# A change to a kernel

A Trainium2 kernel in raw Bass. Each change is traced through the code before it is run; then its result is given, and at the end why.

## The inputs

From the reference program:

~~~python
kernel_name = 'mk_flamingo_gated_d2_seqx_r8_045f1e'
~~~

The reference program's inputs, by name, type and shape:

~~~text
x: float32 [4, 256, 256]
ctx_1024: float32 [4, 1601, 128]
g_xattn: float32 [2]
g_ffn: float32 [2]
L0_xattn_Wq: float32 [256, 256]
L0_xattn_bq: float32 [256]
L0_xattn_Wk: float32 [128, 256]
L0_xattn_bk: float32 [256]
L0_xattn_Wv: float32 [128, 256]
L0_xattn_bv: float32 [256]
L0_xattn_Wkv_dca: float32 [128, 512]
L0_xattn_bkv_dca: float32 [512]
L0_xattn_qn_w: float32 [16]
L0_xattn_qn_b: float32 [16]
L0_xattn_kn_w: float32 [16]
L0_xattn_kn_b: float32 [16]
L0_xattn_kn_dca_w: float32 [16]
L0_xattn_kn_dca_b: float32 [16]
L0_xattn_Wo: float32 [256, 256]
L0_xattn_bo: float32 [256]
L0_ffn_gate_w: float32 [256, 32]
L0_ffn_w_gate: float32 [32, 256, 96]
L0_ffn_w_up: float32 [32, 256, 96]
L0_ffn_w_down: float32 [32, 96, 256]
L1_xattn_Wq: float32 [256, 2048]
L1_xattn_Wk: float32 [128, 2048]
L1_xattn_Wv: float32 [128, 2048]
L1_xattn_Wo: float32 [2048, 256]
L1_xattn_gq: float32 [128]
L1_xattn_gk: float32 [128]
L1_ffn_Wr: float32 [64, 256]
L1_ffn_router_bias: float32 [64]
L1_ffn_affinity: float32 [64, 4]
L1_ffn_te_W1: float32 [128, 256]
L1_ffn_te_b1: float32 [128]
L1_ffn_te_W2: float32 [4, 128]
L1_ffn_te_b2: float32 [4]
L1_ffn_Wg: float32 [64, 256, 64]
L1_ffn_Wu: float32 [64, 256, 64]
L1_ffn_Wd: float32 [64, 64, 256]
L1_ffn_Sg: float32 [2, 256, 256]
L1_ffn_Su: float32 [2, 256, 256]
L1_ffn_Sd: float32 [2, 256, 256]
~~~

## The kernel

This version passes the check below. Parts that the changes do not touch are left out, as marked.

~~~python
from contextlib import ExitStack
import numpy as np
import concourse.bass as bass
from concourse import mybir
F32 = mybir.dt.float32
F32R = mybir.dt.float32r
BF16 = mybir.dt.bfloat16
ALU = mybir.AluOpType
ACT = mybir.ActivationFunctionType
AX = mybir.AxisListType.X
P = 128
B, SQ, D = 4, 256, 256
KV, C = 1601, 128
NT = B * SQ // P
KD = D // P
TB = SQ // P
KT = -(-KV // P)
HALF = 512
# ... lines 19 to 23 left out
COL0 = [P * t for t in range(KT)] + [KMAIN]
HG = 4
# ... lines 26 to 31 stand in the diff
BANK1 = [t % 3 for t in range(KT - 1)] + [3]
KSQ = 7
E1, F1, TOP1, ND = 64, 64, 4, 4
NSH = 2
# ... lines 36 to 41 left out
def primed(count):
    return count + PRIME
class Steps:
    def __init__(self, eng, sem):
        self.eng, self.sem, self.n, self.i, self.per = eng, sem, 0, None, 0
    def did(self, ins):
        ins.then_inc(self.sem, 1)
        self.n += 1
    def wait(self):
        self.eng.wait_ge(self.sem, self.n if self.i is None else self.i * self.per + self.n)
    def do(self, ins):
        self.did(ins)
        self.wait()
    def enter(self, i, per):
        self.i, self.per, self.first = i, per, self.n
    def leave(self, rounds):
        assert self.n - self.first == self.per, (self.n - self.first, self.per)
        self.n = self.first + self.per * rounds
        self.i = None
def at(base, i, per, k):
    return base + k if i is None else i * per + (base + k)
PER0 = 43
def program(nc, a, out, stages=4):
    ctx = ExitStack()
    with ctx:
        def sem(name):
            return ctx.enter_context(nc.semaphore(name))
        def sb(name, shape, dt=F32, scope=ctx):
            return scope.enter_context(nc.sbuf_tensor("s_" + name, shape, dt))
        ps = ctx.enter_context(nc.psum_tensor("ps", [P, 8, 512], F32))
# ... lines 72 to 75 left out
        ones = sb("ones", [P, 8])
# ... lines 77 to 110 left out
        rq0 = sb("rq0", [P, 3, NT * H0], scope=sa)
        on0 = sb("on0", [P, 4 * HG, D0], scope=sa)
# ... lines 113 to 128 stand in the diff
        aff1 = sb("aff1", [ND, E1], scope=sc)
        te1 = sb("te1", [P, KD, P], scope=sc)
        teb1 = sb("teb1", [P, 1], scope=sc)
        te2 = sb("te2", [P, ND], scope=sc)
        teb2 = sb("teb2", [B, ND], scope=sc)
        xm = sb("xm", [P, KD * B], scope=sc)
        h1t = sb("h1t", [P, B], scope=sc)
        td = sb("td", [B, 4, ND], scope=sc)
        tdT = sb("tdT", [ND, B, P], scope=sc)
        rl = sb("rl", [P, NT, E1 + TOPS - TOP1], scope=sc)
        rr = sb("rr", [P, NT, E1 + TOPS - TOP1], scope=sc)
        re = sb("re", [P, NT, E1], scope=sc)
        rw = sb("rw", [P, NT, E1], scope=sc)
        m8 = sb("m8", [P, NT, TOPS], scope=sc)
# ... lines 143 to 150 stand in the diff
        wds = sb("wds", [P, 2, 2, D], F32R, scope=sc)
        xT = sb("xT", [P, 2, KD, NT * P], F32R, scope=sc)
        sg = sb("sg", [P, HALF], scope=sc)
        hh = sb("hh", [P, HALF], scope=sc)
        hw = sb("hw", [P, 2, HALF], scope=sc)
        hs = sb("hs", [P, 2, 2, HALF], F32R, scope=sc)
        sc.close()
# ... lines 158 to 175 left out
        wkv1 = sb("wkv1", [P, H1 * (C + D)], scope=sw)
        sw.close()
# ... lines 178 to 183 stand in the diff
            "x_loaded gates_loaded w0_loaded small0_loaded ctxT0_loaded "
            "router_loaded w1_loaded ctx1_loaded0 ctx1_loaded1 stored "
            "consts_made ident_made dve_steps act_steps pool_steps tanh_made "
            "ln_var ln_std ln_done ln_turned xnT_act xnT_dve "
            "q0_made q0_read q0_var q0_std qst_ready bound_sq bound_root bound0_ready "
            "qn_ready w0_centered q0_squared q0_scale misc_made misc_read k_squared k_sq_read k_var k_std k_normed "
            "hi_ready kst_ready vc_ready vg_ready scores0 probs0 pv0 o0_read "
# ... lines 191 to 197 stand in the diff
            "scores1 probs1 pv1 summed o1_read den_made den_read y1_made y1_added").split()}
        s = type("Sems", (), S)
        xf = a["x"].rearrange("b s d -> (b s) d").rearrange("(t p) d -> p t d", p=P)
        of = out.rearrange("b s d -> (b s) d").rearrange("(t p) d -> p t d", p=P)
        def act_turn(act, k):
            act.wait_ge(s.ln_var, k + 1)
            nc.scalar.activation(lnr[:], lnv[:], ACT.Sqrt).then_inc(s.ln_std, 1)
            for j in range(2):
                act.wait_ge(s.ln_turned, 16 * k + 8 * j + 4)
                nc.scalar.copy(xnT[:, 0, j * HALF:(j + 1) * HALF], ps[:, 2 * j, :]).then_inc(s.xnT_act, 1)
        def act_split(act, k):
# ... lines 209 to 223 stand in the diff
            return qq1[:, part, :].rearrange("p (h t n) -> p h t n", t=TB, n=P)[:, 4 * j:4 * j + 4, t, :]
        def rk_col(t, hp, j, r):
            return rk1[0:r, t, bass.ds(hp * 2 + j, 1)]
# ... lines 227 to 235 left out
        def pe_zero(pe):
            for j in range(4):
# ... lines 238 to 244 stand in the diff
                pe.wait_ge(s.w_split, loaded)
            for g in range(2):
# ... lines 247 to 271 stand in the diff
        MISC = [0, KT0 + 9, KT0 + 18, KT0 + 27]
        MISCB = KT0 + 36
        def misc(b, st, k, last=False):
            return b * MISCB + (MISC0 + MISC[st] + k - (KT0 if last and st else 0))
        def parts(ap):
            return ap.unsqueeze(2).to_broadcast([P, ap.shape[1], 2, D0])
# ... lines 278 to 280 left out
        def store(sp):
            halves = 2 if stages == 4 else 1
            n = NT // halves
            for half in range(halves):
                sp.wait_ge(s.x_updated, stages + half)
                sp.dma_start(of[:, half * n:(half + 1) * n, :], x[:, half * n:(half + 1) * n, :]).then_inc(s.stored, 16)
            sp.wait_ge(s.stored, 16 * halves)
        @block.sync
        def _(sp):
            for name in PRIMED:
                sp.sem_inc(S[name], PRIME)
            sp.dma_start(x[:], xf).then_inc(s.x_loaded, 16)
            for dst, src in ((wkv0[:], a["Wkv0"]), (wdca0[:], a["Wdca0"]), (bkv0[:], a["bkv0"]),
                             (wq0[:], a["L0_xattn_Wq"].rearrange("(k p) n -> p k n", p=P)), (bq0[:], a["bq0"])):
                sp.dma_start(dst, src).then_inc(s.w0_loaded, 16)
            sp.dma_start(ctxT0[:], a["ctxT"][0]).then_inc(s.ctxT0_loaded, 16)
            for dst, src in ((knwb[:], a["knwb"]), (qnw[:], a["qnw"]), (bnd[:], a["bnd"]), (bo0[:], a["bo0"]),
                             (wo0[:], a["L0_xattn_Wo"].rearrange("(k p) n -> p k n", p=P))):
                sp.dma_start(dst, src).then_inc(s.small0_loaded, 16)
            sp.dma_start(tg[:], a["gates"]).then_inc(s.gates_loaded, 16)
# ... lines 301 to 316 stand in the diff
                                 (rb1[:], a["rb1"]), (aff1[:], a["affT"]),
                                 (te1[:], a["te_W1T"].rearrange("(k p) n -> p k n", p=P)),
                                 (teb1[:], a["teb1"]), (te2[:], a["te_W2T"]), (teb2[:], a["teb2"])):
                    sp.dma_start(dst, src).then_inc(s.router_loaded, 16)
            if stages < 2:
# ... lines 322 to 338 stand in the diff
                if b == 0:
                    sp.wait_ge(s.wk_lo, 1)
                else:
                    sp.wait_ge(s.q1_turned, 4 * TB * b)
                sp.dma_start(stage[:, 0:KV], a["ctxT"][b]).then_inc(s.ctx1_loaded0, 16)
                st = stage[:, KV:].rearrange("p (t c) -> p t c", c=C)
                sp.dma_start(st[:, 0:KT - 1, :],
                             a["ctx_1024"][b, 0:P * (KT - 1), :].rearrange("(t p) c -> p t c", p=P)).then_inc(s.ctx1_loaded1, 16)
                sp.dma_start(st[0:ROWS1[-1], KT - 1, :], a["ctx_1024"][b, P * (KT - 1):KV, :]).then_inc(s.ctx1_loaded1, 16)
            if stages < 4:
                return store(sp)
            sp.wait_ge(s.x_updated, 3)
# ... lines 351 to 358 stand in the diff
                    n = slice(j * F1, (j + 1) * F1)
# ... lines 360 to 370 stand in the diff
            me = Steps(pool, s.pool_steps)
            g_ = nc.gpsimd
            me.do(g_.memset(ident[:], 0.0))
            g_.affine_select(out=ident[:], in_=ident[:], compare_op=ALU.not_equal, fill=1.0, base=0,
                             pattern=[[-1, P]], channel_multiplier=1).then_inc(s.ident_made, 1)
            me.did(g_.memset(ones[:], 1.0))
            me.do(g_.memset(vg[:], 1.0))
            for j in range(2):
                for t in (KT0 - 2, KT0 - 1):
                    me.did(g_.affine_select(out=vg[:, j, t], in_=vg[:, j, t], compare_op=ALU.is_gt, fill=0.0, base=ROWS0[t],
                                            pattern=[[0, HG], [0, 2 * D0]], channel_multiplier=-1))
# ... lines 382 to 385 left out
            def keys_hi(g, normed, kst_free):
# ... lines 387 to 393 left out
                g_.tensor_tensor(flat, flat, knwb[:, 1, :], ALU.add).then_inc(s.hi_ready, 1)
            def values_group(g, slot, pv, copied):
# ... lines 396 to 398 left out
                g_.tensor_tensor(vg[:, slot, :, :, 0:D0], vc[:, g], unit(vc[:, g]), ALU.mult).then_inc(s.vg_ready, 1)
            def take_values(g, read):
                pool.wait_ge(s.misc_read, primed(read))
                g_.tensor_tensor(vc[:, g], vx[:, g], unit(vx[:, g]), ALU.mult).then_inc(s.vc_ready, 1)
# ... lines 403 to 411 left out
            g_.tensor_tensor(q3, q3, qnw[:, 1, :].unsqueeze(1).to_broadcast([P, NT - TB, D]), ALU.add).then_inc(s.qn_ready, 1)
# ... lines 413 to 423 left out
            with pool.Fori(0, B - 1) as b:
# ... lines 425 to 427 left out
                me.leave(B - 1)
# ... lines 429 to 478 stand in the diff
            pool.wait_ge(s.wk_hi, 1)
            g_.tensor_tensor(wk1[:, 1, :], stage[:, 0:H1 * D1], wk1[:, 0, :].bitcast(F32), ALU.subtract).then_inc(s.wk_lo, 1)
            me.do(g_.memset(rk1[:], 1.0))
            g_.memset(acc1[:], 0.0).then_inc(s.sums_zeroed, 1)
            for tt in range(NT):
                pool.wait_ge(s.q1_scale, tt + 1)
# ... lines 485 to 499 stand in the diff
            act.wait_ge(s.gates_loaded, 16)
# ... lines 501 to 542 left out
            for j in range(4):
                nc.scalar.copy(xnT[:, j // 2, (j % 2) * HALF:(j % 2 + 1) * HALF], ps[:, j, :]).then_inc(s.cxT_act, 1)
            if stages < 2:
                return
            act_turn(act, 1)
# ... lines 548 to 555 stand in the diff
            act.wait_ge(s.w1_loaded, 16 * 7)
            nc.scalar.copy(wk1[:, 0, :], stage[:, 0:H1 * D1]).then_inc(s.wk_hi, 1)
            for b in range(B):
                act.wait_ge(s.ctx1_loaded0, 16 * (b + 1))
                act.wait_ge(s.scores1, primed(KT * 8 * b))
                nc.scalar.copy(ctxT1[:, 0, 0:KV], stage[:, 0:KV]).then_inc(s.ctxT_hi, 1)
# ... lines 562 to 564 left out
                nc.scalar.copy(ctx1[:, 0:KT - 1, :], st[:, 0:KT - 1, :]).then_inc(s.ctx_kept, 1)
                nc.scalar.copy(ctx1[0:ROWS1[-1], KT - 1, :], st[0:ROWS1[-1], KT - 1, :]).then_inc(s.ctx_kept, 1)
                def take_queries(tt, j):
# ... lines 568 to 572 left out
                    nc.scalar.copy(q1[:, 4 * j:4 * j + 4, :].rearrange("p h d -> p (h d)"), ps[:, 4 + j, :]).then_inc(s.q1_read, 1)
# ... lines 574 to 577 left out
                for q, u, n in key_tiles(b):
# ... lines 579 to 587 left out
                    if q % 2 == 1 and 4 <= u < 8:
                        j = u - 4
                        act.wait_ge(s.qq_made, 4 * tt + j + 1)
                        nc.scalar.copy(qq_out(0, j, q // 2), ps[:, 4 + j, :].rearrange("p (h n) -> p h n", h=4)).then_inc(s.qq_hi, 1)
# ... lines 592 to 597 left out
                nc.scalar.activation(rq1[0:1, 1, 0:1], ones[0:1, 0:1], ACT.Exp).then_inc(s.act_steps, 1)
                with act.Fori(0, H1 // 2) as hp:
                    k = KT * 8 * b
                    for t in range(KT):
                        act.wait_ge(s.scores1, primed(at(k, hp, KT, t + 1)))
                        act.wait_ge(s.pv1, primed(at(k, hp, KT, t - 2 if t >= 3 else t - 3)))
                        act.wait_ge(s.summed, primed(at(k, hp, KT, t - 2 if t >= 3 else t - 3)))
# ... lines 605 to 615 left out
            act.wait_ge(s.tl_shifted, 1)
# ... lines 617 to 626 stand in the diff
            pe.wait_ge(s.w0_centered, 1)
            def bank_free(m):
                pe.wait_ge(s.misc_read, primed(m - 1))
            def project(t, m, par, loaded):
                if t == 0:
                    pe.wait_ge(s.ctxT0_loaded, loaded)
# ... lines 633 to 745 left out
            pe.wait_ge(s.consts_made, 3)
            for t in range(NT):
                nc.tensor.matmul(ps[:, 7, t * E0:(t + 1) * E0], tri[:], selb[:, t, :], start=True, stop=False)
                ins = nc.tensor.matmul(ps[:, 7, t * E0:(t + 1) * E0], onesb[:], pre[:, t, :], start=False, stop=True)
            ins.then_inc(s.pos_made, 1)
            pe.wait_ge(s.w_ready, 1)
            for t in range(NT):
# ... lines 753 to 778 stand in the diff
            pe.wait_ge(s.w1_loaded, 16 * 7)
# ... lines 780 to 792 left out
            for b in range(B):
# ... lines 794 to 809 left out
                for q, u, n in key_tiles(b):
# ... lines 811 to 828 left out
                    product(ps[0:ROWS1[u], n % 4, :], ctx_cols(u),
                            lambda part: wk1[:, part, q * 512:(q + 1) * 512]).then_inc(s.k1_made, 1)
# ... lines 831 to 834 left out
                def scores1(hp, t):
                    if t < KT - 1:
                        pe.wait_ge(s.probs1, primed(hp * KT + (k0 + (t - 2 if t >= 3 else t - 3))))
                    product(ps[0:ROWS1[t], BANK1[t], :], ctx_cols(t),
                            lambda part: qq1[:, part, bass.ds(hp * (2 * SQ), 2 * SQ)]).then_inc(s.scores1, 1)
# ... lines 840 to 882 left out
            for t in range(NT):
                for k in range(KD):
                    nc.tensor.matmul(ps[:, 7, t * E1:(t + 1) * E1], xnT[:, k, t * P:(t + 1) * P], wr1[:, k, :],
                                     start=k == 0, stop=False)
                ins = nc.tensor.matmul(ps[:, 7, t * E1:(t + 1) * E1], tdT[:, t // TB, :], aff1[:], start=False, stop=True)
            ins.then_inc(s.logits_made, 1)
            pe.wait_ge(s.w_ready, 2)
            for t in range(NT):
# ... lines 891 to 926 stand in the diff
            me = Steps(dve, s.dve_steps)
            def statistics(tiles):
                for t in tiles:
                    me.did(v.bn_stats(bn[:, t, :], x[:, t, :]))
                me.wait()
                for t in tiles:
                    me.did(v.bn_aggr(mv[:, t, :], bn[:, t, :]))
            def norm(k):
# ... lines 935 to 938 left out
                for t in range(NT):
                    v.tensor_scalar(xn[:, t, :], x[:, t, :], mv[:, t, 0:1], lnv[:, t:t + 1],
                                    ALU.subtract, ALU.mult).then_inc(s.ln_done, 1)
                for j in range(2):
                    dve.wait_ge(s.ln_turned, 16 * k + 8 * (j + 1))
                    v.tensor_copy(xnT[:, 1, j * HALF:(j + 1) * HALF], ps[:, 2 * j + 1, :]).then_inc(s.xnT_dve, 1)
# ... lines 945 to 1001 left out
            def normed_keys(g, free):
                if free is not None:
                    dve.wait_ge(s.hi_ready, free)
                v.tensor_tensor(kgroup(kc, g), kgroup(kx, g), bc(s1[:, g * KT0 * HG:(g + 1) * KT0 * HG], D0),
                                ALU.mult).then_inc(s.k_normed, 1)
            def stack_queries(tile, g):
# ... lines 1008 to 1011 left out
                v.tensor_tensor(qst[:, 1, :, 1::2, :].bitcast(F32R), parts(qhead(tile, 1, g)), qst[:, 1, :, 0::2, :],
                                ALU.subtract).then_inc(s.qst_ready, 1)
            def qhead(tile, t, g):
                return qn[:, bass.ds(tile + t, 1), g * HG:(g + 1) * HG, :].rearrange("p t h d -> p (t h) d")
            def read_queries(slot, m, par, free):
                if free is not None:
                    dve.wait_ge(s.scores0, primed(free))
                dve.wait_ge(s.misc_made, m + 1)
                src = ps[:, 6 + par, :].rearrange("p (a n) -> p a n", a=2)
                me.did(v.tensor_copy(qg[0:64, slot, :, 0, :], src[0:64]))
                v.tensor_copy(qg[64:P, slot, :, 1, :], src[64:P]).then_inc(s.misc_read, 1)
            def keys_lo(g, ready):
                dve.wait_ge(s.hi_ready, ready)
                v.tensor_tensor(kst[:, :, 2:4, :].bitcast(F32R), parts(kgroup(kc, g)),
                                kst[:, :, 0:2, :], ALU.subtract).then_inc(s.kst_ready, 1)
# ... lines 1027 to 1041 left out
            def take_queries(j):
                dve.wait_ge(s.q0_made, j + 1)
                v.tensor_tensor(qn[:, 2 * j:2 * j + 2, :, :].rearrange("p t h d -> p t (h d)"),
                                ps[:, 4 + j, :].rearrange("p (t n) -> p t n", t=2),
                                bq0[:].unsqueeze(1).to_broadcast([P, 2, D]), ALU.add).then_inc(s.q0_read, 1)
# ... lines 1047 to 1119 left out
            def update(src, gate, half, last):
                xs = x[:, half * 4:half * 4 + 4, :].rearrange("p t n -> p (t n)")
                ins = v.scalar_tensor_tensor(out=xs, in0=src, scalar=tg[:, gate:gate + 1], in1=xs, op0=ALU.mult, op1=ALU.add)
                if last:
                    ins.then_inc(s.x_updated, 1)
                    dve.wait_ge(s.x_updated, last)
# ... lines 1126 to 1128 left out
            for half in range(2):
                update(ks[:, half * 4 * D:(half + 1) * 4 * D], 0, half, half)
            if stages < 2:
                return
            def shifted(E, k):
                dve.wait_ge(s.logits_made, k)
                lg = ps[:, 7, 0:NT * E].rearrange("p (t e) -> p t e", t=NT)
                me.do(v.tensor_copy(rr[:, :, 0:E], lg))
# ... lines 1137 to 1162 stand in the diff
            for t in range(NT):
                me.did(v.max(m8[:, t, :], re[:, t, 0:E0]))
            me.wait()
            for t in range(NT):
                me.did(v.match_replace(rr[:, t, 0:E0], m8[:, t, :], re[:, t, 0:E0], -1.0))
# ... lines 1168 to 1176 left out
            me.do(v.tensor_tensor(rw[:, :, 0:E0], rw[:, :, 0:E0], bc(rsm[:, 2, :], E0), ALU.mult))
            dve.wait_ge(s.pos_made, 1)
# ... lines 1179 to 1189 stand in the diff
            norm(2)
            dve.wait_ge(s.w1_loaded, 16 * 7)
# ... lines 1192 to 1200 left out
            for b in range(B):
# ... lines 1202 to 1208 left out
                v.tensor_tensor(ctxT1[:, 1, 0:KV], stage[:, 0:KV], ctxT1[:, 0, 0:KV].bitcast(F32), ALU.subtract).then_inc(s.ctxT_lo, 1)
                for q, u, n in key_tiles(b):
# ... lines 1211 to 1227 left out
                    if q % 2 == 1 and 5 <= u < 9:
                        j = u - 5
                        dve.wait_ge(s.qq_hi, 4 * tt + j + 1)
                        v.tensor_tensor(qq_out(1, j, q // 2), ps[:, 4 + j, :].rearrange("p (h n) -> p h n", h=4),
                                        qq_out(0, j, q // 2).bitcast(F32), ALU.subtract).then_inc(s.qq_read, 1)
# ... lines 1233 to 1236 left out
                with dve.Fori(0, H1 // 2) as hp:
                    me.enter(hp, 3)
                    k0 = KT * 8 * b
                    for t in range(KT):
                        r = ROWS1[t]
                        pt = p1[:, BANK1[t], :, :].rearrange("p a n -> p (a n)")
                        dve.wait_ge(s.probs1, primed(at(k0, hp, KT, t + 1)))
                        if t == 0:
                            dve.wait_ge(s.den_made, primed(at(8 * b, hp, 1, 0)))
                            v.tensor_copy(dsum[:], pt).then_inc(s.summed, 1)
                        else:
                            dve.wait_ge(s.summed, primed(at(k0, hp, KT, t)))
                            v.tensor_tensor(dsum[0:r, :], dsum[0:r, :], pt[0:r, :], ALU.add).then_inc(s.summed, 1)
                    dve.wait_ge(s.pv1, primed(at(k0, hp, KT, KT)))
                    v.tensor_copy(oT1[:], ps[:, 4, :]).then_inc(s.o1_read, 1)
                    dve.wait_ge(s.den_made, primed(at(8 * b, hp, 1, 1)))
                    v.reciprocal(rd1[:], ps[:, 7, 0:4]).then_inc(s.den_read, 1)
                    dve.wait_ge(s.den_read, primed(at(8 * b, hp, 1, 1)))
                    dve.wait_ge(s.y1_made, at(8 * b, hp, 1, 1))
# ... lines 1256 to 1266 left out
                    dve.wait_ge(s.y1_added, primed(at(8 * b, hp, 1, 1)))
# ... lines 1268 to 1280 left out
            v.tensor_scalar(td[:, 0, :], td[:, 1, :], td[:, 2, 0:1], None, ALU.subtract).then_inc(s.tl_shifted, 1)
# ... lines 1282 to 1295 left out
            for t in range(NT):
                me.did(v.match_replace(rr[:, t, :], m8[:, t, :], rl[:, t, :], FAR))
            me.wait()
            me.do(v.tensor_scalar(rr[:, :, 0:E1], rr[:, :, 0:E1], 0.5 * FAR, None, ALU.is_gt))
            me.do(v.tensor_tensor(rw[:], re[:], rr[:, :, 0:E1], ALU.mult))
            me.do(v.tensor_reduce(rsm[:, 1, :], rw[:], AX, ALU.add))
            me.do(v.scalar_tensor_tensor(out=rsm[:, 2, :], in0=rsm[:, 3, :], scalar=1e-8, in1=rsm[:, 1, :],
# ... lines 1303 to 1316 stand in the diff
def _layout(i):
    import numpy as np
    def rows(v, n=128):
        return np.ascontiguousarray(np.broadcast_to(v, (n,) + v.shape))
# ... lines 1321 to 1365 left out
~~~

## The check

Each version is built for the chip and then run in the instruction-level simulator with its race detector on. The run must end, and the outputs must be finite and agree with the reference within bounds. A version can fail by a data race, a semaphore race, a deadlock, NaN or inf, wrong values, a read of memory that it has not written, or a refusal by the build. The simulator fills memory that was never written with NaN and refuses most reads of bytes that still belong to an earlier tile. The race detector takes semaphore waits and drains, with what follows from them, as order. Queue order serves between TensorE's matmuls and transposes, except in the row-tile case below; on another engine it does not order a compute instruction's write after an earlier compute instruction's read, whatever the distance. It also counts as data races, when nothing orders them, two engines on one PSUM bank and 32-partition quadrant, reads included; two matmuls from different row tiles of one tiling mode into one bank and quadrant; and two Pool instructions in which different Q7 cores both read or both write the same 16 partitions, the cores being counted from each operand's start partition. A wait on an engine's compute instruction covers its earlier compute instructions. Most reads of SBUF or PSUM bytes last written under another tensor's name are refused, padding included.

## Change 1, to the kernel above

~~~diff
--- before.py
+++ after.py
@@ -26,6 +26,8 @@
 NG = H0 // HG
 SCALE0 = D0 ** -0.5
 E0, I0, TOP0 = 32, 96, 8
+U0 = E0 * I0 // P
+PIECES0 = (((0, 0, 96, 0), (1, 0, 32, 96)), ((1, 32, 64, 0), (2, 0, 64, 64)), ((2, 64, 32, 0), (3, 0, 96, 32)))
 CAP = 2 * (B * SQ * TOP0 // E0)
 H1, D1 = 16, 128
 ROWS1 = [P] * (KT - 1) + [KV - P * (KT - 1)]
@@ -113,16 +115,12 @@
         sa.close()
         tri = sb("tri", [P, P], BF16)
         onesb = sb("onesb", [P, P], BF16)
-        sel1 = sb("sel1", [P, E1, F1], BF16)
-        wT1a = sb("wT1a", [P, NT * P], BF16)
-        wT1b = sb("wT1b", [P, NT * P], BF16)
         g1 = sb("g1", [P, 4])
         g1r = sb("g1r", [P, 3, D1])
         zb = sb("zb", [P, HALF], BF16)
-        ones512 = sb("ones512", [1, NT * P], BF16)
         sc = ExitStack()
-        sel0 = sb("sel0", [3 * E0, E0, I0], BF16, scope=sc)
-        wT0 = sb("wT0", [3 * E0, NT * P], BF16, scope=sc)
+        wtf = sb("wtf", [E1, NT * P], scope=sc)
+        wB = sb("wB", [P, 2, NT * P], scope=sc)
         gatew = sb("gatew", [P, KD, E0], scope=sc)
         wr1 = sb("wr1", [P, KD, E1], scope=sc)
         rb1 = sb("rb1", [P, E1], scope=sc)
@@ -143,8 +141,6 @@
         rsm = sb("rsm", [P, 6, NT], scope=sc)
         selb = sb("selb", [P, NT, E0], BF16, scope=sc)
         pre = sb("pre", [P, NT, E0], BF16, scope=sc)
-        mid0 = sb("mid0", [E1, NT * P], BF16, scope=sc)
-        rem1 = sb("rem1", [E1, NT * P], scope=sc)
         wgu = sb("wgu", [P, 2, 2, KD, P], scope=sc)
         wd = sb("wd", [P, 2, D], scope=sc)
         wgus = sb("wgus", [P, 2, 2, 2, KD, P], F32R, scope=sc)
@@ -178,6 +174,8 @@
         qq1 = sb("qq1", [P, 2, H1 * SQ], F32R, scope=se)
         se.close()
         acc1 = xn
+        w0s = nc.dram_tensor("w0s", (E0, NT * P), F32, kind="Internal").ap()
+        w1s = nc.dram_tensor("w1s", (E1, NT * P), F32, kind="Internal").ap()
         wvT1 = wkv1[:, 0:H1 * C].rearrange("p (h c) -> p h c", h=H1)
         wo1 = wkv1[:, H1 * C:].rearrange("p (h n) -> p h n", h=H1)
         S = {n: sem(n) for n in (
@@ -191,7 +189,7 @@
             "ctx_made cx_turned cxT_act y0_made x_updated "
             "logits_made r_shifted r_exp sel_ready pos_made w_ready w_turned wT_ready "
             "xm_ready te_made te_gelu tl_made tl_shifted tl_exp td_ready td_turned tdT_ready "
-            "g_made u_made w_made silu_made h1_made h_made hs_hi hs_lo down_done wslot0 wslot1 w_split xT_hi xT_lo "
+            "g_made u_made silu_made h1_made h_made hs_hi hs_lo down_done wslot0 wslot1 bslot0 bslot1 wT_stored w_split xT_hi xT_lo "
             "m1_made m1_read bound1_ready "
             "k1_made k1_squared k1_reduced k1_var k1_std rk1_ready sums_zeroed q1_scale wk_hi wk_lo ctxT_hi ctxT_lo ctx_kept "
             "q1_made q1_read q1_var q1_std q1_normed q1_turned q1T_ready qq_made qq_hi qq_read "
@@ -209,15 +207,19 @@
             for j in range(KD):
                 act.wait_ge(s.xnT_dve if j else s.xnT_act, 2 * (k + 1))
                 nc.scalar.copy(xT[:, 0, j, :], xnT[:, j, :]).then_inc(s.xT_hi, 1)
-        def act_ffn(act, u0, i, units, rows):
+        def act_ffn(act, u0, i, units, q0):
             for j in range(units):
-                u = at(u0, i, 4, j)
                 act.wait_ge(s.g_made, at(u0, i, 4, j + 1))
-                act.wait_ge(s.h1_made, primed(u))
-                nc.scalar.activation(sg[0:rows, :], ps[0:rows, 4, :], ACT.Silu).then_inc(s.silu_made, 1)
+                if q0 is None:
+                    act.wait_ge(s.h_made, primed(at(u0, i, 4, j)))
+                else:
+                    act.wait_ge(s.h1_made, primed(at(q0, i, 4, j)))
+                    if i is None or j == 0:
+                        act.wait_ge(s.h_made, primed(u0))
+                nc.scalar.activation(sg[:], ps[:, 4, :], ACT.Silu).then_inc(s.silu_made, 1)
                 act.wait_ge(s.h_made, primed(at(u0, i, 4, j + 1)))
-                act.wait_ge(s.down_done, primed(at(u0 + (2 if u0 >= 2 * E0 else 1), i, 4, j - 1)))
-                nc.scalar.copy(hs[0:rows, j % 2, 0, :], hw[0:rows, j % 2, :]).then_inc(s.hs_hi, 1)
+                act.wait_ge(s.down_done, primed(at(u0 + (2 if u0 >= 2 * U0 else 1), i, 4, j - 1)))
+                nc.scalar.copy(hs[:, j % 2, 0, :], hw[:, j % 2, :]).then_inc(s.hs_hi, 1)
         def key_tiles(b):
             return [(q, u, (4 * b + q) * KT + u) for q in range(4) for u in range(KT)]
         def qq_out(part, j, t):
@@ -238,7 +240,7 @@
                 ins = nc.tensor.matmul(ps[:, j, :], zb[:, 0:P], zb[:], start=True, stop=False, skip_group_check=True)
             ins.then_inc(s.down_done, 1)
         PRODUCT = ((0, 0), (0, 1), (1, 0))
-        def pe_up(pe, u0, i, j, rows, weight, loaded):
+        def pe_up(pe, u0, i, j, loaded):
             slot, half = j // 2 % 2, j % 2
             n = slice(half * HALF, (half + 1) * HALF)
             if half == 0:
@@ -247,25 +249,20 @@
                 if g == 0:
                     pe.wait_ge(s.silu_made, at(u0, i, 4, j))
                 else:
-                    pe.wait_ge(s.h1_made, primed(at(u0, i, 4, j)))
+                    pe.wait_ge(s.h_made, primed(at(u0, i, 4, j)))
                 ops = [(k, w, x_) for k in range(KD) for w, x_ in PRODUCT]
                 for c, (k, w, x_) in enumerate(ops):
-                    ins = nc.tensor.matmul(ps[0:rows, 4 + g, :], wgus[:, slot, w, g, k, 0:rows], xT[:, x_, k, n],
+                    ins = nc.tensor.matmul(ps[:, 4 + g, :], wgus[:, slot, w, g, k, :], xT[:, x_, k, n],
                                            start=c == 0, stop=c == len(ops) - 1)
                 ins.then_inc(s.u_made if g else s.g_made, 1)
-            pe.wait_ge(s.h_made, primed(at(u0, i, 4, j)))
-            parts = weight(i, j)
-            for k, (sel, wt) in enumerate(parts):
-                ins = nc.tensor.matmul(ps[0:rows, 6, :], sel, wt[:, n], start=k == 0, stop=k == len(parts) - 1)
-            ins.then_inc(s.w_made, 1)
-        def pe_down(pe, u0, i, j, rows):
+        def pe_down(pe, u0, i, j):
             slot, half = j // 2 % 2, j % 2
             pe.wait_ge(s.hs_lo, primed(at(u0, i, 4, j + 1)))
             for t in range(4):
                 tt = half * 4 + t
                 for h, w in PRODUCT:
                     ins = nc.tensor.matmul(ps[:, tt // 2, (tt % 2) * D:(tt % 2 + 1) * D],
-                                           hs[0:rows, j % 2, h, t * P:(t + 1) * P], wds[0:rows, slot, w, :],
+                                           hs[:, j % 2, h, t * P:(t + 1) * P], wds[:, slot, w, :],
                                            start=False, stop=False, skip_group_check=True)
             ins.then_inc(s.down_done, 1)
         MISC0 = KT0 + 1 + 7
@@ -301,16 +298,26 @@
             for b in range(1, B):
                 sp.wait_ge(s.misc_made, KT0 if b == 1 else misc(b - 2, 0, 1 + KT0))
                 sp.dma_start(ctxT0[:], a["ctxT"][b]).then_inc(s.ctxT0_loaded, 16)
-            def weights(slot, split, g_src, u_src, d_src, rows):
+            def unit0(i, m, split):
+                slot, w = m % 2, s.wslot1 if m % 2 else s.wslot0
                 if split is not None:
                     sp.wait_ge(s.w_split, split)
-                w = s.wslot1 if slot else s.wslot0
-                cols = slice(0, rows)
-                for j, src in enumerate((g_src, u_src)):
-                    sp.dma_start(wgu[:, slot, j, :, cols], src.rearrange("(k p) n -> p k n", p=P)).then_inc(w, 16)
-                sp.dma_start(wd[cols, slot, :], d_src).then_inc(w, 16)
-            def expert0(e, slot, split):
-                weights(slot, split, a["L0_ffn_w_gate"][e], a["L0_ffn_w_up"][e], a["L0_ffn_w_down"][e], I0)
+                for de, c, n, r in PIECES0[m % 3]:
+                    e = i * 8 + (m // 3 * 4 + de)
+                    for j, name in enumerate(("L0_ffn_w_gate", "L0_ffn_w_up")):
+                        sp.dma_start(wgu[:, slot, j, :, r:r + n], a[name][e][:, c:c + n].rearrange("(k p) n -> p k n", p=P)).then_inc(w, 16)
+                    sp.dma_start(wd[r:r + n, slot, :], a["L0_ffn_w_down"][e][c:c + n, :]).then_inc(w, 16)
+            def shares0(i, m, free):
+                slot, w = m % 2, s.bslot1 if m % 2 else s.bslot0
+                if free is not None:
+                    sp.wait_ge(s.h1_made, primed(free))
+                for de, c, n, r in PIECES0[m % 3]:
+                    e = i * 8 + (m // 3 * 4 + de)
+                    sp.dma_start(wB[r:r + n, slot, :], w0s[bass.ds(e, 1), :].to_broadcast([n, NT * P])).then_inc(w, 16)
+            def store_shares(dst, E, k):
+                sp.wait_ge(s.wT_ready, k)
+                sp.dma_start(dst, wtf[0:E, :]).then_inc(s.wT_stored, 16)
+                sp.wait_ge(s.wT_stored, 16 * k)
             def load_router():
                 for dst, src in ((gatew[:], a["L0_ffn_gate_w"].rearrange("(k p) n -> p k n", p=P)),
                                  (wr1[:], a["WrT"].rearrange("(k p) n -> p k n", p=P)),
@@ -322,17 +329,25 @@
                 return store(sp)
             sp.wait_ge(s.x_updated, 1)
             load_router()
-            expert0(0, 0, None)
-            expert0(1, 1, None)
+            unit0(0, 0, None)
+            unit0(0, 1, None)
             for dst, src in ((stage[:, 0:H1 * D1], a["L1_xattn_Wk"]), (wvT1, a["WvT1"]),
                              (wo1, a["L1_xattn_Wo"].rearrange("(h d) n -> d h n", d=D1)),
                              (wkT1[:], a["WkT1"]),
                              (wq1[:], a["L1_xattn_Wq"].rearrange("(k p) n -> p k n", p=P)),
                              (g1[:, 0:2], a["g1"]), (g1r[:, 0:2, :], a["g1r"])):
                 sp.dma_start(dst, src).then_inc(s.w1_loaded, 16)
-            with sp.Fori(1, E0 // 2) as i:
-                for slot in range(2):
-                    expert0(i * 2 + slot, slot, i * 2 + (slot - 1))
+            store_shares(w0s, E0, 1)
+            shares0(0, 0, None)
+            shares0(0, 1, None)
+            with sp.Fori(0, U0 // 6 - 1) as i:
+                for m in range(2, 8):
+                    unit0(i, m, i * 6 + (m - 1))
+                    shares0(i, m, i * 12 + (2 * m - 2))
+            for m in range(2, 6):
+                i = U0 // 6 - 1
+                unit0(i, m, i * 6 + m - 1)
+                shares0(i, m, i * 12 + 2 * m - 2)
             if stages < 3:
                 return store(sp)
             for b in range(B):
@@ -351,8 +366,13 @@
             load_router()
             def shared(j, slot, split):
                 i, cols = j // 2, slice(j % 2 * P, (j % 2 + 1) * P)
-                weights(slot, split, a["L1_ffn_Sg"][i, :, cols], a["L1_ffn_Su"][i, :, cols], a["L1_ffn_Sd"][i, cols, :], P)
-            def pair1(e, slot, split):
+                if split is not None:
+                    sp.wait_ge(s.w_split, split)
+                w = s.wslot1 if slot else s.wslot0
+                for k, src in enumerate((a["L1_ffn_Sg"][i, :, cols], a["L1_ffn_Su"][i, :, cols])):
+                    sp.dma_start(wgu[:, slot, k, :, :], src.rearrange("(k p) n -> p k n", p=P)).then_inc(w, 16)
+                sp.dma_start(wd[:, slot, :], a["L1_ffn_Sd"][i, cols, :]).then_inc(w, 16)
+            def pair1(e, slot, split, free):
                 sp.wait_ge(s.w_split, split)
                 w = s.wslot1 if slot else s.wslot0
                 for j in range(2):
@@ -360,11 +380,18 @@
                     for k, name in enumerate(("L1_ffn_Wg", "L1_ffn_Wu")):
                         sp.dma_start(wgu[:, slot, k, :, n], a[name][e * 2 + j].rearrange("(k p) n -> p k n", p=P)).then_inc(w, 16)
                     sp.dma_start(wd[n, slot, :], a["L1_ffn_Wd"][e * 2 + j]).then_inc(w, 16)
+                w = s.bslot1 if slot else s.bslot0
+                sp.wait_ge(s.h1_made, primed(free))
+                for j in range(2):
+                    sp.dma_start(wB[j * F1:(j + 1) * F1, slot, :], w1s[bass.ds(e * 2 + j, 1), :].to_broadcast([F1, NT * P])).then_inc(w, 16)
             for j in range(2 * NSH):
-                shared(j, j % 2, None if j < 2 else E0 + j - 1)
-            with sp.Fori(0, E1 // 4) as i:
+                shared(j, j % 2, None if j < 2 else U0 + j - 1)
+            store_shares(w1s, E1, 2)
+            for r in range(2):
+                pair1(r, r, U0 + 2 * NSH + r - 1, 2 * U0)
+            with sp.Fori(1, E1 // 4) as i:
                 for slot in range(2):
-                    pair1(i * 2 + slot, slot, i * 2 + (E0 + 2 * NSH + slot - 1))
+                    pair1(i * 2 + slot, slot, i * 2 + (U0 + 2 * NSH + slot - 1), i * 4 + (2 * U0 + 2 * slot - 2))
             store(sp)
         @block.gpsimd
         def _(pool):
@@ -429,50 +456,36 @@
             for st in range(NG):
                 step(B - 1, st, True)
             pool.wait_ge(s.x_updated, 1)
-            me.did(g_.memset(tri[:], 1.0))
-            me.do(g_.memset(sel0[:], 0.0))
+            me.do(g_.memset(tri[:], 1.0))
             g_.affine_select(out=tri[:], in_=tri[:], compare_op=ALU.is_gt, fill=0.0, base=0,
                              pattern=[[1, P]], channel_multiplier=-1).then_inc(s.consts_made, 1)
             g_.memset(onesb[:], 1.0).then_inc(s.consts_made, 1)
             g_.memset(zb[:], 0.0).then_inc(s.consts_made, 1)
-            for j in range(3):
-                me.do(g_.affine_select(out=sel0[:], in_=sel0[:], compare_op=ALU.not_equal, fill=1.0, base=-j * E0,
-                                       pattern=[[-1, E0], [0, I0]], channel_multiplier=1))
-            g_.memset(ones512[:], 1.0).then_inc(s.consts_made, 1)
-            def tables1():
-                g_.memset(wT1b[:], 0.0).then_inc(s.consts_made, 1)
-                me.do(g_.memset(sel1[:], 0.0))
-                for j in range(2):
-                    me.do(g_.affine_select(out=sel1[:], in_=sel1[:], compare_op=ALU.not_equal, fill=1.0, base=-j * E1,
-                                           pattern=[[-1, E1], [0, F1]], channel_multiplier=1))
-                g_.memset(ones512[0:1, 0:1], 1.0).then_inc(s.consts_made, 1)
             def stream_rest(k):
                 pool.wait_ge(s.xT_hi, KD * k)
                 g_.tensor_tensor(xT[:, 1], xnT[:], xT[:, 0].bitcast(F32), ALU.subtract).then_inc(s.xT_lo, 1)
-            def split_weights(slot, loaded, free, rows):
+            def split_weights(slot, loaded, free):
                 pool.wait_ge(s.wslot1 if slot else s.wslot0, loaded)
                 if free is not None:
                     pool.wait_ge(s.down_done, primed(free))
-                cols = slice(0, rows)
-                gu = wgu[:, slot].rearrange("p g k n -> p (g k) n")[:, :, cols]
-                gus = [wgus[:, slot, part].rearrange("p g k n -> p (g k) n")[:, :, cols] for part in range(2)]
-                d, ds = wd[cols, slot, :], [wds[cols, slot, part, :] for part in range(2)]
+                gu = wgu[:, slot].rearrange("p g k n -> p (g k) n")
+                gus = [wgus[:, slot, part].rearrange("p g k n -> p (g k) n") for part in range(2)]
+                d, ds = wd[:, slot, :], [wds[:, slot, part, :] for part in range(2)]
                 me.did(g_.tensor_tensor(gus[0], gu, ones[:, 0:1].unsqueeze(2).to_broadcast(list(gu.shape)), ALU.mult))
-                me.do(g_.tensor_tensor(ds[0], d, ones[cols, 0:1].to_broadcast(list(d.shape)), ALU.mult))
+                me.do(g_.tensor_tensor(ds[0], d, ones[:, 0:1].to_broadcast(list(d.shape)), ALU.mult))
                 me.did(g_.tensor_tensor(gus[1], gu, gus[0].bitcast(F32), ALU.subtract))
                 g_.tensor_tensor(ds[1], d, ds[0].bitcast(F32), ALU.subtract).then_inc(s.w_split, 1)
             if stages < 2:
                 return
             for e in range(2):
-                split_weights(e, 48, None, I0)
+                split_weights(e, 96, None)
                 if e == 0:
                     stream_rest(1)
-            with pool.Fori(1, E0 // 2) as i:
+            with pool.Fori(1, U0 // 2) as i:
                 me.enter(i - 1, 6)
                 for slot in range(2):
-                    split_weights(slot, i * 48 + 48, i * 4 + (2 * slot - 1), I0)
-                me.leave(E0 // 2 - 1)
-            tables1()
+                    split_weights(slot, i * 96 + 96, i * 4 + (2 * slot - 1))
+                me.leave(U0 // 2 - 1)
             if stages < 3:
                 return
             pool.wait_ge(s.ln_turned, 48)
@@ -485,15 +498,15 @@
                 g_.tensor_tensor(q1, q1, rq1[:, 1, :].unsqueeze(2).to_broadcast([P, H1, D1]), ALU.mult).then_inc(s.q1_normed, 1)
             if stages < 4:
                 return
-            base, m0 = 48 * E0 // 2, 2 + 2 * E0
+            base, m0 = 96 * U0 // 2, 2 + 2 * U0
             for j in range(2 * NSH):
-                split_weights(j % 2, base + 48 * (j // 2 + 1), None if j < 2 else m0 + 2 * (j - 1), P)
+                split_weights(j % 2, base + 48 * (j // 2 + 1), None if j < 2 else m0 + 2 * (j - 1))
                 if j == 0:
                     stream_rest(2)
             with pool.Fori(0, E1 // 4) as i:
                 me.enter(i, 6)
                 for slot in range(2):
-                    split_weights(slot, i * 96 + (base + 96 + 96), i * 4 + (m0 + 2 * (2 * NSH + slot - 1)), P)
+                    split_weights(slot, i * 96 + (base + 96 + 96), i * 4 + (m0 + 2 * (2 * NSH + slot - 1)))
                 me.leave(E1 // 4)
         @block.scalar
         def _(act):
@@ -548,8 +561,8 @@
             act_split(act, 1)
             act.wait_ge(s.r_shifted, 1)
             nc.scalar.activation(re[:, :, 0:E0], rl[:, :, 0:E0], ACT.Exp).then_inc(s.r_exp, 1)
-            with act.Fori(0, E0 // 2) as i:
-                act_ffn(act, 0, i, 4, I0)
+            with act.Fori(0, U0 // 2) as i:
+                act_ffn(act, 0, i, 4, 0)
             if stages < 3:
                 return
             act_turn(act, 2)
@@ -617,10 +630,10 @@
             nc.scalar.activation(td[:, 1, :], td[:, 0, :], ACT.Exp).then_inc(s.tl_exp, 1)
             act.wait_ge(s.r_shifted, 2)
             nc.scalar.activation(re[:], rl[:, :, 0:E1], ACT.Exp).then_inc(s.r_exp, 1)
-            u0 = 2 * E0
-            act_ffn(act, u0, None, 8, P)
+            u0 = 2 * U0
+            act_ffn(act, u0, None, 8, None)
             with act.Fori(0, E1 // 4) as i:
-                act_ffn(act, u0 + 8, i, 4, P)
+                act_ffn(act, u0 + 8, i, 4, u0)
         @block.tensor
         def _(pe):
             pe.wait_ge(s.ident_made, 1)
@@ -753,26 +766,22 @@
                 ins = nc.tensor.transpose(ps[0:E0, 4 + t // 4, (t % 4) * P:(t % 4 + 1) * P], rw[:, t, 0:E0], ident[:])
             ins.then_inc(s.w_turned, 1)
             pe.wait_ge(s.wT_ready, 1)
-            pe.wait_ge(s.consts_made, 4)
             pe_zero(pe)
-            def weight0(i, j):
-                e = i * 2 + j // 2
-                return [(sel0[:, bass.ds(e, 1), :].rearrange("p e n -> p (e n)"), wT0)]
             pe.wait_ge(s.xT_lo, 1)
-            pe_up(pe, 0, 0, 0, I0, weight0, 1)
-            last = E0 // 2 - 1
+            pe_up(pe, 0, 0, 0, 1)
+            last = U0 // 2 - 1
             with pe.Fori(0, last) as i:
                 for j in range(4):
                     if j < 3:
-                        pe_up(pe, 0, i, j + 1, I0, weight0, i * 2 + ((j + 1) // 2 + 1))
+                        pe_up(pe, 0, i, j + 1, i * 2 + ((j + 1) // 2 + 1))
                     else:
                         i1 = i + 1
-                        pe_up(pe, 0, i1, 0, I0, weight0, i1 * 2 + 1)
-                    pe_down(pe, 0, i, j, I0)
+                        pe_up(pe, 0, i1, 0, i1 * 2 + 1)
+                    pe_down(pe, 0, i, j)
             for j in range(4):
                 if j < 3:
-                    pe_up(pe, 4 * last, None, j + 1, I0, lambda _, jj: weight0(last, jj), 2 * last + (j + 1) // 2 + 1)
-                pe_down(pe, 4 * last, None, j, I0)
+                    pe_up(pe, 4 * last, None, j + 1, 2 * last + (j + 1) // 2 + 1)
+                pe_down(pe, 4 * last, None, j)
             if stages < 3:
                 return
             pe_turn(pe, 2)
@@ -891,36 +900,29 @@
                 ins = nc.tensor.transpose(ps[0:E1, 4 + t // 4, (t % 4) * P:(t % 4 + 1) * P], rw[:, t, :], ident[:])
             ins.then_inc(s.w_turned, 1)
             pe.wait_ge(s.wT_ready, 2)
-            pe.wait_ge(s.consts_made, 6)
             pe_zero(pe)
-            u0 = 2 * E0
-            def weight_one(i, j):
-                return [(onesb[0:1, :], ones512)]
-            def weight1(i, j):
-                e = i * 4 + j // 2 * 2
-                sel = sel1[:].rearrange("p e n -> p (e n)")[:, bass.ds(e * F1, 2 * F1)]
-                return [(sel, wT1a), (sel, wT1b)]
+            u0, first = 2 * U0, U0 + 2 * NSH
             pe.wait_ge(s.xT_lo, 2)
-            pe_up(pe, u0, None, 0, P, weight_one, E0 + 1)
+            pe_up(pe, u0, None, 0, U0 + 1)
             for j in range(8):
                 if j < 7:
-                    pe_up(pe, u0, None, j + 1, P, weight_one, E0 + (j + 1) // 2 + 1)
+                    pe_up(pe, u0, None, j + 1, U0 + (j + 1) // 2 + 1)
                 else:
-                    pe_up(pe, u0 + 8, None, 0, P, lambda i, jj: weight1(0, jj), E0 + 2 * NSH + 1)
-                pe_down(pe, u0, None, j, P)
+                    pe_up(pe, u0 + 8, None, 0, first + 1)
+                pe_down(pe, u0, None, j)
             last = E1 // 4 - 1
             with pe.Fori(0, last) as i:
                 for j in range(4):
                     if j < 3:
-                        pe_up(pe, u0 + 8, i, j + 1, P, weight1, i * 2 + (E0 + 2 * NSH + (j + 1) // 2 + 1))
+                        pe_up(pe, u0 + 8, i, j + 1, i * 2 + (first + (j + 1) // 2 + 1))
                     else:
                         i1 = i + 1
-                        pe_up(pe, u0 + 8, i1, 0, P, weight1, i1 * 2 + (E0 + 2 * NSH + 1))
-                    pe_down(pe, u0 + 8, i, j, P)
+                        pe_up(pe, u0 + 8, i1, 0, i1 * 2 + (first + 1))
+                    pe_down(pe, u0 + 8, i, j)
             for j in range(4):
                 if j < 3:
-                    pe_up(pe, u0 + 8 + 4 * last, None, j + 1, P, lambda _, jj: weight1(last, jj), 2 * last + (E0 + 2 * NSH + (j + 1) // 2 + 1))
-                pe_down(pe, u0 + 8 + 4 * last, None, j, P)
+                    pe_up(pe, u0 + 8 + 4 * last, None, j + 1, 2 * last + (first + (j + 1) // 2 + 1))
+                pe_down(pe, u0 + 8 + 4 * last, None, j)
         @block.vector
         def _(dve):
             v = nc.vector
@@ -1137,26 +1139,26 @@
                 me.do(v.tensor_reduce(rsm[:, 0, :], rr[:, :, 0:E], AX, ALU.max))
                 v.tensor_tensor(rl[:, :, 0:E], rr[:, :, 0:E], bc(rsm[:, 0, :], E), ALU.subtract).then_inc(s.r_shifted, 1)
                 dve.wait_ge(s.r_exp, k)
-            def weights_parts(E, dsts, k):
+            def keep_shares(E, k):
                 dve.wait_ge(s.w_turned, k)
-                wt = ps[0:E, 4:6, :].rearrange("p a n -> p (a n)")
-                me.do(v.tensor_copy(dsts[0], wt))
-                me.do(v.tensor_tensor(rem1[0:E, :], wt, dsts[0], ALU.subtract))
-                me.did(v.tensor_copy(dsts[1], rem1[0:E, :]))
-                me.do(v.tensor_copy(mid0[0:E, :], rem1[0:E, :]))
-                v.tensor_tensor(dsts[2], rem1[0:E, :], mid0[0:E, :], ALU.subtract).then_inc(s.wT_ready, 1)
-            def ffn(u0, i, units, rows):
+                v.tensor_copy(wtf[0:E, :], ps[0:E, 4:6, :].rearrange("p a n -> p (a n)")).then_inc(s.wT_ready, 1)
+            def ffn(u0, i, units, q0):
                 for j in range(units):
-                    dve.wait_ge(s.silu_made, at(u0, i, 4, j + 1))
+                    n = slice((j % 2) * HALF, (j % 2 + 1) * HALF)
+                    if q0 is not None:
+                        dve.wait_ge(s.silu_made, at(u0, i, 4, j + 1))
+                        if j % 2 == 0:
+                            dve.wait_ge(s.bslot1 if j // 2 else s.bslot0, at(8 * q0, i, 32, 32))
+                        dve.wait_ge(s.h_made, primed(at(u0, i, 4, j)))
+                        v.tensor_tensor(hh[:], sg[:], wB[:, j // 2, n], ALU.mult).then_inc(s.h1_made, 1)
+                        dve.wait_ge(s.h1_made, primed(at(q0, i, 4, j + 1)))
+                    else:
+                        dve.wait_ge(s.silu_made, at(u0, i, 4, j + 1))
                     dve.wait_ge(s.u_made, at(u0, i, 4, j + 1))
-                    dve.wait_ge(s.h_made, primed(at(u0, i, 4, j)))
-                    v.tensor_tensor(hh[0:rows, :], sg[0:rows, :], ps[0:rows, 5, :], ALU.mult).then_inc(s.h1_made, 1)
-                    dve.wait_ge(s.h1_made, primed(at(u0, i, 4, j + 1)))
-                    dve.wait_ge(s.w_made, at(u0, i, 4, j + 1))
-                    dve.wait_ge(s.down_done, primed(at(u0 + (2 if u0 >= 2 * E0 else 1), i, 4, j - 1)))
-                    v.tensor_tensor(hw[0:rows, j % 2, :], hh[0:rows, :], ps[0:rows, 6, :], ALU.mult).then_inc(s.h_made, 1)
+                    dve.wait_ge(s.down_done, primed(at(u0 + (2 if u0 >= 2 * U0 else 1), i, 4, j - 1)))
+                    v.tensor_tensor(hw[:, j % 2, :], sg[:] if q0 is None else hh[:], ps[:, 5, :], ALU.mult).then_inc(s.h_made, 1)
                     dve.wait_ge(s.hs_hi, primed(at(u0, i, 4, j + 1)))
-                    v.tensor_tensor(hs[0:rows, j % 2, 1, :], hw[0:rows, j % 2, :], hs[0:rows, j % 2, 0, :].bitcast(F32),
+                    v.tensor_tensor(hs[:, j % 2, 1, :], hw[:, j % 2, :], hs[:, j % 2, 0, :].bitcast(F32),
                                     ALU.subtract).then_inc(s.hs_lo, 1)
             norm(1)
             shifted(E0, 1)
@@ -1179,11 +1181,11 @@
             wf = rw[:, :, 0:E0]
             v.scalar_tensor_tensor(out=wf, in0=ps[:, 7, 0:NT * E0].rearrange("p (t e) -> p t e", t=NT), scalar=float(CAP),
                                    in1=wf, op0=ALU.is_lt, op1=ALU.mult).then_inc(s.w_ready, 1)
-            weights_parts(E0, [wT0[0:E0, :], wT0[E0:2 * E0, :], wT0[2 * E0:3 * E0, :]], 1)
-            with dve.Fori(0, E0 // 2) as i:
-                ffn(0, i, 4, I0)
+            keep_shares(E0, 1)
+            with dve.Fori(0, U0 // 2) as i:
+                ffn(0, i, 4, 0)
             for half in range(2):
-                dve.wait_ge(s.down_done, primed(2 * E0 + half))
+                dve.wait_ge(s.down_done, primed(2 * U0 + half))
                 update(ps[:, 2 * half:2 * half + 2, :].rearrange("p a n -> p (a n)"), 2, half, 2 * half)
             if stages < 3:
                 return
@@ -1303,14 +1305,13 @@
                                          op0=ALU.mult, op1=ALU.add))
             me.do(v.reciprocal(rsm[:, 4, :], rsm[:, 2, :]))
             v.tensor_tensor(rw[:], rw[:], bc(rsm[:, 4, :], E1), ALU.mult).then_inc(s.w_ready, 1)
-            dve.wait_ge(s.consts_made, 6)
-            weights_parts(E1, [wT1a[0:E1, :], wT1a[E1:2 * E1, :], wT1b[0:E1, :]], 2)
-            u0 = 2 * E0
-            ffn(u0, None, 8, P)
+            keep_shares(E1, 2)
+            u0 = 2 * U0
+            ffn(u0, None, 8, None)
             with dve.Fori(0, E1 // 4) as i:
-                ffn(u0 + 8, i, 4, P)
+                ffn(u0 + 8, i, 4, u0)
             for half in range(2):
-                dve.wait_ge(s.down_done, primed(2 + 2 * E0 + 8 + E1 - 1 + half))
+                dve.wait_ge(s.down_done, primed(2 + 2 * U0 + 8 + E1 - 1 + half))
                 xs = x[:, half * 4:half * 4 + 4, :].rearrange("p t n -> p (t n)")
                 v.scalar_tensor_tensor(out=xs, in0=ps[:, 2 * half:2 * half + 2, :].rearrange("p a n -> p (a n)"), scalar=tg[:, 3:4],
                                        in1=xs, op0=ALU.mult, op1=ALU.add).then_inc(s.x_updated, 1)
~~~

### Trace

1. The hunks in order.
- Constants: `U0` = 32·96/128 = 24, and `PIECES0`.
- SBUF: `sel1`, `wT1a`, `wT1b`, `ones512`, `sel0`, `wT0`, `mid0`, `rem1` go; `wtf` [64,1024] fp32 and `wB` [128,2,1024] fp32 come.
- DRAM: `w0s`, `w1s`.
- Semaphores: `w_made` goes; `bslot0`, `bslot1`, `wT_stored` come.
- `act_ffn`: waits on `sg`, full rows.
- `pe_up`/`pe_down`: bank 6 product gone, bank 5 guarded by `h_made`.
- SP: `unit0`, `shares0`, `store_shares`, new loops, `pair1` with shares.
- Pool: tables gone, full-width splits, new counts.
- ACT, PE, DVE: loop counts from `U0`; `keep_shares`; `ffn` multiplies by `wB`.

2. Do the pieces tile the experts? Three units hold 384 rows, four experts of 96. Unit 0 has e0 columns 0..95 in rows 0..95 and e1 0..31 in rows 96..127. Unit 1 has e1 32..95 in rows 0..63 and e2 0..63 in rows 64..127. Unit 2 has e2 64..95 in rows 0..31 and e3 in rows 32..127. Every unit fills all 128 rows, so `wgu[:, slot]`, `wd` and `wB[:, slot]` are fully written before the full-width reads.

3. SP expert index. `e = i * 8 + (m // 3 * 4 + de)`. Trip i=0 handles m=2..7: m=2 gives experts 2,3; m=3 gives 4,5; m=7 gives 9,10. Unit 7 is piece set 1 of the third group, whose base is expert 8. That agrees. `Fori(0, 3)` covers units 2..19, and the tail with i=3, m=2..5 covers 20..23, ending at expert 24+4+3=31. Slot `m % 2` is the unit parity, since 6i is even.

4. Reuse of load slots. Unit n=6i+m waits `w_split` ≥ n-1, the split of unit n-2, the last user. Shares wait `h1_made` ≥ 12i+2m-2 = 2n-2, both halves of units 0..n-2. For n=2 that is 2; for n=13 (i=2, m=1 is held as i=1, m=7) it is 12+12=24; for n=23 it is 36+8=44. Each is exact. `primed` is used on `h1_made` as it was before, and the new unprimed semaphores are waited without it.

5. DMA counts. A unit issues 2 pieces × 3 = 6 DMAs, 96 on its slot; Pool waits 96, then `i*96+96`. The 12 units per slot give 1152, which is `base = 96 * U0 // 2`. Shared pieces add 48 twice, then pairs add 96: `i * 96 + (base + 96 + 96)` for i=0 is 1344 = 1152+96+96. `bslot` gets 32 a unit: DVE waits `at(0, i, 32, 32)`; layer 1 starts at 8·48=384 = 12·32. Every wait is for the whole total. Can later increments meet an earlier wait? The next load of a slot waits `w_split`, after Pool's wait (the first two shared loads come behind SP's wait `x_updated` ≥ 3 instead); the next shares wait `h1_made`, after DVE's. The Trainium skill's warning about two in-flight DMAs on one semaphore is thereby met.

6. The DRAM bounce. DVE writes `wtf[0:E]` from banks 4 and 5 and increments `wT_ready`. SP waits that, starts the store, and waits `wT_stored` ≥ 16k before it starts any broadcast. The skill says a DMA that reads an earlier DMA's bytes needs this completion wait; it is there. Rows 0..31 of `w0s` and 0..63 of `w1s` are all written. The broadcast repeats a source row, which the skill's DMA rules allow. Both are SP DMAs without cast. Flattened token order is t·128+p in `wtf`, the same order that `xT` uses, and `n` selects the same half.

7. Can `wtf` be rewritten in layer 1 while its first store reads it? SP waited that store before shares; `bslot0` then orders DVE behind it. In layer 1 the first `wB` write waits `wT_ready` ≥ 2 and `h1_made` ≥ 48, so all layer 0 reads and the attention between are behind it. The same chain orders aliased attention bytes.

8. PSUM. Bank 4: g of half j waits `silu_made` ≥ j, the previous reader. Bank 5 is now read by the `hw` product, which increments `h_made`; `pe_up` waits `h_made` ≥ j for u. Keeping `h1_made` there would have been early, and it was changed. Bank 6 is no longer written or read in the FFN. Before the first half, PE waits `wT_ready`, so the copy out of banks 4 and 5 is over.

9. `sg`. In routed halves `h1` reads it, and ACT waits `h1_made` ≥ j. In shared halves the `hw` product reads it, and ACT waits `h_made` at 48+j. At the change from shared to pairs, `h1_made` ≥ 48 is met already; is `sg` overwritten early? `act.wait_ge(s.h_made, primed(u0))` has u0=56 there, i.e. 48+8 products done. Closed by that line.

10. DVE buffers. `hh` write j waits `h_made` ≥ j, the previous reader; its reader waits `h1_made` ≥ j+1. `hw[j % 2]` waits `down_done` through half j-2, which follows both `hs_hi` and `hs_lo`. `hs[:, j % 2, 0, :]` is guarded by ACT's same `down_done` wait. With i=5, j=2 in layer 0 the count is 20+1+1=22: one zeroing and 21 downs, halves 0..20; half 22 needs the down of 20. Exact. The products take one PSUM operand at most, and the `h1` product takes two SBUF operands starting at partition 0.

11. Deadlock? PE issues up(j+1) before down(j). Its u part needs h of half j, which needs silu j, u j, shares, and downs through j-2: all issued earlier. Up of unit n+1 needs split n+1, which needs downs of unit n-1, issued. SP's load of unit n sits behind shares n-1, which wait `h1` of unit n-3. No cycle. The first shares wait `wT_ready`, which depends on router loads issued earlier.

12. Layer 1 indices. Shared j≥2 waits U0+j-1; pair r waits U0+4+r-1, the split of shared 2+r. Pair p=2i+slot needs `h1_made` ≥ 48+2(p-1) = 4i+2·slot+46, as written. Pool's `m0` = 50 counts two zeroings and 48 downs. The end waits are 49 for layer 0 and 2+48+8+64 = 122 for layer 1, with one less for half 0. All agree.

13. Pool and constants. `consts_made` now reaches 3; PE waits 3 before `tri`/`onesb`, which also covers `zb`. The waits for 4 and 6 are all removed in the printed lines. Each split has 3 counted steps, so two give `per` 6. The step counter follows `did` by itself.

14. Space. Outer tensors drop 8192+2048+2048+2048 = 14336 bytes; the `sc` scope loses 14336 and gains 4096+8192, a net loss of 2048. The placement of `stage` and `wkv1` beyond the live `sc` bytes is in left-out lines and is not decided here; a smaller scope makes new overlap less likely.

15. Weighing. No count or order failed. Arithmetic keeps fp32 shares, finer than the three bf16 parts. The riskiest access is DVE's read of `wB`, closed by the `bslot` wait with `at(8 * q0, i, 32, 32)` and by SP's `h1_made` wait on reuse. What stays open is the left-out layout and the builder's acceptance of the dynamic broadcast from an internal DRAM tensor. The forecast is a pass.

Verdict before the run: it passes the check (chance of passing: 82 in 100).

### Result

The version passed the check. It also gave the right result on a Trainium2 chip.

## Why change 1 passed

A near version deadlocked:

~~~text
DeadlockException: Deadlock detected!
simulate(): machine quiescent with 42 timeline(s) still parked — deadlock:
  core 0 I-10603: parked on SemWait { wait: SyncWait { sync_type: semaphore, id: 181, ant_name: Some("bslot0"), wait_mode: sem_ge_reg, wait_value: None, wait_reg: Some("DVE_tmp_10599") }, receive_overhead_ns: 11 }
  core 0 I-10713: parked on SemWait { wait: SyncWait { sync_type: semaphore, id: 174, ant_name: Some("h1_made"), wait_mode: sem_ge_reg, wait_value: None, wait_reg: Some("SP_tmp_473") }, receive_overhead_ns: 0 }
[cut]
~~~

From that version to this one:

~~~diff
--- before.py
+++ after.py
@@ -1149,5 +1149,5 @@
                         dve.wait_ge(s.silu_made, at(u0, i, 4, j + 1))
                         if j % 2 == 0:
-                            dve.wait_ge(s.bslot1 if j // 2 else s.bslot0, at(16 * q0, i, 32, 0) + 32)
+                            dve.wait_ge(s.bslot1 if j // 2 else s.bslot0, at(8 * q0, i, 32, 32))
                         dve.wait_ge(s.h_made, primed(at(u0, i, 4, j)))
                         v.tensor_tensor(hh[:], sg[:], wB[:, j // 2, n], ALU.mult).then_inc(s.h1_made, 1)
~~~

The easiest place to break is the base of DVE's wait on the share slots. `h1_made` counts routed halves: two per unit over two slots, so four halves per unit in one slot. Layer 0 ends with 48 halves, hence 12 units per slot. `shares0` issues two DMAs of 16 per unit, so `bslot0` then stands at 12·32 = 384. For pairs `q0` is 48, and `at(8 * q0, i, 32, 32)` gives 416 on the first trip: exactly 384 plus that pair's two DMAs.

The near version used `at(16 * q0, i, 32, 0) + 32`. With `q0` = 0 this is identical, so layer 0 cannot expose it. In layer 1 it asks for 768 + 32 = 800, while SP has issued only 416. SP reaches the next pair for that slot in `pair1` and waits for `h1_made` of 4 + 48 − 2 = 50 (primed); the count stays at 48, because DVE makes no product before its wait ends.

The printed part of the message names these two semaphores, a DVE register on `bslot0` and an SP register on `h1_made`; the trip is likely the first pair. The deciding rule is in the code: a wait's base must equal the increments already issued, and SP must be able to issue the increments that a wait asks for without needing products behind that wait.

The trace in hindsight. The forecast was right. Step 5 decided it, with `8·48=384 = 12·32`; step 12 gave the matching `4i+2·slot+46`, and step 11 the absence of a cycle. One remark is false: step 15's "finer than the three bf16 parts". Each bf16 part holds 8 significant bits and each remainder is taken exactly, so three parts carry the 24 bits of fp32 (underflow aside); the new shares are as fine, not finer, and the verdict does not rest on it. Step 14 left the space to left-out lines and took no verdict from them. The result settles both open doubts: the layout fits, and the builder accepts the dynamic broadcast from `w0s` and `w1s`. The chip run gave the right result as well.

To carry over. When a semaphore continues across two phases and its base is derived from another semaphore's count, recompute the conversion for the second phase, where the base is no longer zero, from the increments really issued per slot.
